# A change to a kernel

A Trainium2 kernel in raw Bass. Each change is traced through the code before it is run; then its result is given, and at the end why.

## The inputs

From the reference program:

~~~python
kernel_name = 'mk_adaln_d1_jaxref_r8_9ac680'
_drawn_inputs = setup_inputs
def setup_inputs(seed: int=0):
    np.random.seed(seed)
    _w = jnp.asarray
    def _L0_attn_setup():
        import jax, jax.numpy as jnp
        import numpy as np
        B, S, D = (1, 512, 128)
        H, W = (16, 64)
        HD = D // H
        key = jax.random.key(seed)
        k1, k2, k3 = jax.random.split(key, 3)
        x = jax.random.normal(k1, (B, S, D), dtype=jnp.float32)
        w_qkv = jax.random.normal(k2, (D, 3 * D), dtype=jnp.float32) * 0.02
        w_out = jax.random.normal(k3, (D, D), dtype=jnp.float32) * 0.02
        return {'x': x, 'w_qkv': w_qkv, 'w_out': w_out}
    _L0_attn_in = _L0_attn_setup()
    def _L0_ffn_setup():
        import jax, jax.numpy as jnp
        import numpy as np
        DIM = 128
        HID = 352
        E = 8
        TOPK = 2
        B, S = (4, 128)
        key = jax.random.key(seed)
        k_x, k_g, k1, k2, k3 = jax.random.split(key, 5)
        scale_d = 1.0 / np.sqrt(DIM)
        scale_h = 1.0 / np.sqrt(HID)
        return {'x': jax.random.normal(k_x, (B, S, DIM), dtype=jnp.float32), 'Wg': jax.random.normal(k_g, (E, DIM), dtype=jnp.float32) * scale_d, 'W1': jax.random.normal(k1, (E, HID, DIM), dtype=jnp.float32) * scale_d, 'W3': jax.random.normal(k3, (E, HID, DIM), dtype=jnp.float32) * scale_d, 'W2': jax.random.normal(k2, (E, DIM, HID), dtype=jnp.float32) * scale_h}
    _L0_ffn_in = _L0_ffn_setup()
    _L0_c = _w((lambda *s: np.random.randn(*s).astype(np.float32) * 0.05)(8, 128))
    _L0_wmod = _w((lambda *s: np.random.randn(*s).astype(np.float32) * 0.05)(128, 6 * 128) * 128 ** (-0.5))
    _d = {'L0_attn_x': _L0_attn_in['x'], 'L0_attn_w_qkv': _L0_attn_in['w_qkv'], 'L0_attn_w_out': _L0_attn_in['w_out'], 'L0_ffn_Wg': _L0_ffn_in['Wg'], 'L0_ffn_W1': _L0_ffn_in['W1'], 'L0_ffn_W3': _L0_ffn_in['W3'], 'L0_ffn_W2': _L0_ffn_in['W2'], 'L0_c': _L0_c, 'L0_wmod': _L0_wmod}
    _x0 = _d['L0_attn_x']
    _d['L0_attn_x'] = jax.random.normal(jax.random.fold_in(jax.random.key(seed), 1), (8, 256, 128), dtype=_x0.dtype)
    del _x0
    return _d
def setup_inputs(seed=0):
    import zlib
    import numpy as np
    out = dict(_drawn_inputs(seed))
    spreads = {}
    factors = {'L0_attn_w_qkv': 8.0, 'L0_attn_w_out': 8.0}
    for name, (base, spread) in spreads.items():
        noise = np.random.default_rng([zlib.crc32(name.encode()), seed]).standard_normal(out[name].shape)
        drawn = base * np.exp(spread * noise) if base else spread * noise
        out[name] = jnp.asarray(drawn.astype(out[name].dtype))
    for name, factor in factors.items():
        out[name] = (out[name] * factor).astype(out[name].dtype)
    return out
~~~

## The kernel

This version passes the check below. Parts that the changes do not touch are left out, as marked.

~~~python
from contextlib import ExitStack
import concourse.bass as bass
from concourse import mybir
F32 = mybir.dt.float32
BF16 = mybir.dt.bfloat16
I32 = mybir.dt.int32
U32 = mybir.dt.uint32
ALU = mybir.AluOpType
ACT = mybir.ActivationFunctionType
AX_X = mybir.AxisListType.X
P = 128
B, S, D = 8, 256, 128
H, W = 16, 64
HD = D // H
E, TOPK, HID = 8, 2, 352
EPS = 1e-5
NT = B * S // P
TOKENS = B * S
# ... lines 19 to 22 left out
N_EARLY = (COUNTED * TOPK * S - E * (P - 1)) // P
# ... lines 24 to 30 left out
WE = 2 * HID + KT * D
LANE = 40
WIN = W + S
# ... lines 34 to 40 stand in the diff
def _columns(table, names):
    at = 0
    for name, n in names:
        table[name] = (at, at + n)
        at += n
    return at
N_CF = _columns(CF, [("ident", P), ("headmask", H), ("iota8", E), ("base8", E), ("tokid", 2 * NT),
# ... lines 48 to 54 stand in the diff
    mod_rows = nc.dram_tensor("mod_rows", [B, 4 * D], F32, kind="Internal").ap()
    with ExitStack() as ctx:
        def sb(name, shape, dt=F32):
            return ctx.enter_context(nc.sbuf_tensor(name, shape, dt))
        def sem(name):
            return ctx.enter_context(nc.semaphore(name))
        pairs = [ctx.enter_context(nc.psum_tensor(f"pair{i}", [P, 1024], F32)) for i in range(4)]
        bank = [pairs[i // 2][:, (i % 2) * 512:(i % 2) * 512 + 512] for i in range(8)]
        X, Y, Z = pairs[0], pairs[1], pairs[2]
        Z0, Z1, M0, M1 = bank[4], bank[5], bank[6], bank[7]
        S_BANKS = (bank[0], bank[1], bank[2], bank[3])
        F_BANKS = (bank[0], bank[1], bank[4], bank[5])
        XT_BANK, H1_BANK, H3_BANK = bank[2], (bank[3], bank[0]), (bank[7], bank[1])
# ... lines 68 to 70 left out
        cb_sb = sb("cb_sb", [P, CB_USED], BF16)
        ct_sb = sb("ct_sb", [P, B])
        wqkv_sb = sb("wqkv_sb", [P, 3 * D])
# ... lines 74 to 79 stand in the diff
        idle = sb("idle", [P, 512], BF16)
        mod_t = sb("mod_t", [P, 2 * B])
        mod_s = sb("mod_s", [B, 4 * D])
        mod_a = sb("mod_a", [B, 2, D])
# ... lines 84 to 97 stand in the diff
        k_sb = [sb(f"k_sb{i}", [P, WIN]) for i in range(2)]
        v_lane = [sb(f"v_lane{i}", [P, 4 * H, LANE]) for i in range(2)]
        nd = sb("nd", [P, 4, 4, 32])
# ... lines 101 to 107 stand in the diff
        stats2 = sb("stats2", [P, 2, 6])
        mv2 = sb("mv2", [P, 2, 2])
        veps2 = sb("veps2", [P, 2])
# ... lines 111 to 159 left out
            return cr_sb[:, a:z]
        def cb_(name):
            a, z = CB[name]
# ... lines 163 to 175 stand in the diff
            return x_all[:, t, :]
        ld_c = sem("ld_c")
        ld_x0 = sem("ld_x0")
# ... lines 179 to 181 left out
        ld_b = sem("ld_b")
# ... lines 183 to 190 left out
        mod_t_ready = sem("mod_t_ready")
        mod_mm = sem("mod_mm")
        mod_done = sem("mod_done")
# ... lines 194 to 200 stand in the diff
        rest_ready = sem("rest_ready")
        nd_ready = sem("nd_ready")
        t_done = sem("t_done")
        negt_ready = sem("negt_ready")
# ... lines 205 to 214 left out
        qk_done = sem("qk_done")
# ... lines 216 to 220 left out
        kz_done = sem("kz_done")
        v_done = sem("v_done")
        v_copied = sem("v_copied")
        rt_done = sem("rt_done")
        sums_inverted = sem("sums_inverted")
# ... lines 226 to 229 left out
        y_done = sem("y_done")
        x2_ready = sem("x2_ready")
# ... lines 232 to 241 left out
        sc8_ready = sem("sc8_ready")
        top8_ready = sem("top8_ready")
        ix8_ready = sem("ix8_ready")
        hot1_ready = sem("hot1_ready")
        hot_ready = sem("hot_ready")
        hot2_ready = sem("hot2_ready")
        prefix_done = sem("prefix_done")
        junk_ready = sem("junk_ready")
# ... lines 250 to 285 left out
        def finish_part(eng, i):
            part = slice(PART * i, PART * i + PART)
            gb = mod(i, 3).unsqueeze(1).to_broadcast([P, PART, D])
# ... lines 289 to 317 left out
        def _(sp):
            xv = x.rearrange("b (a p) d -> p (b a) d", p=P)
            sp.dma_start(x_all[:, 0:4, :], xv[:, 0:4, :]).then_inc(ld_x0, 16)
            sp.dma_start(ct_sb[:, :], c_t).then_inc(ld_c, 16)
            sp.dma_start(wmod_sb[:, 0:2 * D], wmod[:, 0:2 * D]).then_inc(ld_c, 16)
            sp.dma_start(cf_sb[:, :], cf).then_inc(ld_f, 16)
# ... lines 324 to 329 stand in the diff
                sp.dma_start(wout_sb[64 * r:64 * r + 64, :], wv[r]).then_inc(ld_o, 16)
            sp.dma_start(wg_sb[:, :], wg_t).then_inc(ld_o, 16)
            sp.dma_start(cr_sb[:, :], cr).then_inc(ld_o, 16)
            sp.wait_ge(mod_done, 1)
            sp.dma_start(mod_rows, mod_s[:, :]).then_inc(mod_out, 16)
            sp.wait_ge(mod_out, 16)
            sp.dma_start(mod_bc[:, :], mod_rows.rearrange("b n -> (b n)").partition_broadcast(P)).then_inc(mod_in, 16)
            sp.dma_start(we_sb[:, :], we).then_inc(ld_e, 16)
            def load(s, r):
                if after(s, 4):
                    sp.wait_ge(xt_done, s - 3)
                    sp.wait_ge(ix_ready, s - 3)
                row = sp.value_load(table[0:1, bass.ds(s, 1)], min_val=0, max_val=N_ROWS - P)
                sp.dma_start(xt_in[r][:, :], routed[bass.ds(row, P), :]).then_inc(xt_loaded[r], 16)
            sp.wait_ge(table_ready, 1)
            for r in range(2):
                sp.wait_ge(scattered[r], 16 + 64 * ((COUNTED + 1 - r) // 2))
            for s in range(N_EARLY - 1):
                load(s, s % 4)
            sp.wait_ge(ends_ready, 1)
            sp_pads = [e for e in range(E) if e not in ACT_PADS]
            for e in sp_pads:
                pad(sp, e, padded[0])
            load(N_EARLY - 1, (N_EARLY - 1) % 4)
            sp.wait_ge(table_ready, 2)
            sp.wait_ge(padded[0], 16 * len(sp_pads))
            sp.wait_ge(padded[1], 16 * len(ACT_PADS))
            for r in scattered:
                sp.wait_ge(r, 16 + 64 * (B // 2))
            n_fours = late_fours(sp)
            with sp.Fori(N_EARLY // 4, n_fours + N_EARLY // 4) as k:
                for r in range(4):
                    load(k * 4 + r, r)
            for r in range(4):
                sp.wait_ge(y_out[r], n_fours * 16 + 4 * N_EARLY)
            rv = ranked.rearrange("(t p k) d -> p t (k d)", k=TOPK, p=P)
            for i in range(PARTS):
                part = slice(PART * i, PART * (i + 1))
                sp.dma_start(fin_y[:, part, :, :].rearrange("p t k d -> p t (k d)"),
                             rv[:, part, :]).then_inc(fin_in[i], 16)
            ov = out.rearrange("b (a p) d -> p (b a) d", p=P)
            for i in range(PARTS):
                part = slice(PART * i, PART * (i + 1))
                sp.wait_ge(part_done[i], 1)
                sp.dma_start(ov[:, part, :], fin_b[:, part, :]).then_inc(fin_out, 16)
            sp.wait_ge(fin_out, 16 * PARTS)
        @block.tensor
        def _(pe):
            mm = pe.matmul
            def warm_up(n):
                for _ in range(n):
                    mm(bank[2], idle[:, 0:P], idle[:, :], start=True, stop=True)
            def norm_t(b, m):
                pe.wait_ge(normed_ready, b + 1)
                pe.transpose(m[:, 0:P], normed[:, 0, :], ident)
# ... lines 385 to 395 stand in the diff
                b, pair = g // 2, g % 2
                par = b % 2
                if g >= 2:
# ... lines 399 to 411 stand in the diff
                elif pair == 0:
                    pe.wait_ge(k_copied, b + 1)
                    pe.wait_ge(km_pool, b)
# ... lines 415 to 421 stand in the diff
            def neg_max_t(g):
                pe.wait_ge(nd_ready, g + 1)
                for quad in range(4):
                    last = mm(M1[:, quad * P:quad * P + P], nd_high[:, quad, :, :, 1].rearrange("p j i -> p (j i)"), ident_b, start=True, stop=True)
                last.then_inc(t_done, 1)
            def scores_t(g):
                b, pair = g // 2, g % 2
                par = b % 2
                pe.wait_ge(negt_ready, g + 1)
# ... lines 431 to 442 left out
                for j in range(4):
                    mm(F_BANKS[j], group(ones_b, j), group(negt, j), start=True, stop=False, skip_group_check=True)
                for a in range(2):
                    c = 2 * pair + a
                    for j in range(4):
# ... lines 448 to 458 stand in the diff
                par = b % 2
                pe.wait_ge(exp_z, g + 1)
                pe.wait_ge(v_copied, b + 1)
                for quad in range(4):
                    for a in range(2):
                        c = 2 * pair + a
                        at = (quad // 2) * P + a * W
                        low = HD * (1 - quad % 2)
                        for j in range(4):
                            last = mm(group(Z0, j)[:, at:at + W], v_lane[par][:, c * H + 4 * j + quad, low:low + 32],
                                      pt[:, j, quad * P + a * W:quad * P + a * W + W], start=(quad == 0 and a == 0),
                                      stop=(quad % 2 == 1), skip_group_check=True)
# ... lines 471 to 483 stand in the diff
                for p in range(2):
                    last = pe.transpose(m[:, p * P:(p + 1) * P], o_n[:, p, :], ident)
                last.then_inc(ont_done, 1)
            def out_project(e, m):
                pe.wait_ge(ont_copied, e + 1)
                pe.wait_ge(woutg_ready, e + 1)
                for p in range(2):
                    last = mm(m[:, p * D:(p + 1) * D], on_t[:, p, :], wout_g[:, :], start=True, stop=True,
                              skip_group_check=True)
                last.then_inc(y_done, 1)
            def h2_transpose(e, m):
                pe.wait_ge(h2_ready, e + 1)
# ... lines 496 to 502 stand in the diff
                    at = GATE_AT + p * E
                    last = mm(m[:, at:at + E], h2_t[:, p, :], wg_sb[:, :], start=True, stop=True,
                              skip_group_check=True)
                last.then_inc(gate_done, 1)
            def prefix(e, m):
                pe.wait_ge(hot_ready, e + 1)
                for p in range(2):
                    at = m[:, PREFIX_AT + p * E:PREFIX_AT + (p + 1) * E]
                    mm(at, cb_("before"), hot_b[:, p, :], start=True, stop=False, skip_group_check=True)
                    if p:
                        mm(at, ones_b, hot_b[:, 0, :], start=False, stop=False, skip_group_check=True)
                    last = mm(at, ones_b, hot_sum[:, :], start=False, stop=True, skip_group_check=True)
                last.then_inc(prefix_done, 1)
            def count(m):
                mm(m[:, 0:E], ones_b, hot_sum[:, :], start=True, stop=True).then_inc(count_done, 1)
            def period0(b):
                if 1 <= b < B:
                    scores(2 * b + 1)
                if b >= 2:
                    pe.wait_ge(exp_z, 2 * b)
                    h2_transpose(b - 2, Z1)
                if 1 <= b < B - 1:
# ... lines 525 to 532 stand in the diff
                if b == B - 1:
                    pe.wait_ge(rows_ready, COUNTED)
                    count(M1)
                if b + 1 < B:
# ... lines 537 to 543 stand in the diff
                    if b + 1 < B:
# ... lines 545 to 550 stand in the diff
                    pe.wait_ge(max_y, 2)
                    warm_up(WARM[3])
                if b + 1 < B:
                    scores(2 * b + 2)
                if b >= 1:
# ... lines 556 to 573 stand in the diff
            warm_up(WARM[0])
            pe.wait_ge(ld_c, 32)
            pe.wait_ge(silu_done, 1)
            mm(Z0[:, 0:B], wmod_sb[:, D:2 * D], silu_c[:, :], start=True, stop=True)
            mm(Z0[:, B:2 * B], wmod_sb[:, 0:D], silu_c[:, :], start=True, stop=True).then_inc(mod_t_mm, 1)
            warm_up(WARM[1])
            pe.wait_ge(ld_m, 16)
            mm(Z1[0:B, :], silu_c[:, :], wmod_sb[:, 2 * D:6 * D], start=True, stop=True).then_inc(mod_mm, 1)
            pe.wait_ge(ld_f, 16)
            norm_t(0, M0)
            warm_up(WARM[2])
# ... lines 585 to 594 stand in the diff
            project_qk(1)
            scores(1)
            pe.wait_ge(v_copied, 1)
# ... lines 598 to 609 left out
            def step(s, r, stages, aside):
                if "h" in stages:
                    n = (r + 1) % 2
                    pe.wait_ge(xt_copied, s + 2)
                    mm(H1_BANK[n][:, 0:HID], x_t[n][:, :], weights((r + 1) % 4, 0, HID), start=True,
                       stop=True).then_inc(h1_done, 1)
                    mm(H3_BANK[n][:, 0:HID], x_t[n][:, :], weights((r + 1) % 4, HID, HID), start=True,
                       stop=True).then_inc(h3_done, 1)
                aside("mid")
                if "t" in stages:
                    pe.wait_ge(gated_ready, s + 1)
                    for k in range(KT):
                        last = pe.transpose(GT_BANK[r % 2][:, k * P:(k + 1) * P],
                                            gated[r % 2][:, k * P:(k + 1) * P], ident)
                    last.then_inc(gt_done, 1)
                if "x" in stages:
# ... lines 626 to 631 left out
                    pe.transpose(XT_BANK[:, 0:P], xt_in[q][:, 0:D], ident).then_inc(xt_done, 1)
                if "y" in stages:
# ... lines 634 to 637 left out
                    for k in range(KT):
                        last = mm(Y_BANK[:, 0:D], gated_t[n][:, k * P:(k + 1) * P],
                                  weights((r - 1) % 4, 2 * HID + k * D, D), start=(k == 0), stop=(k == KT - 1))
                    last.then_inc(ye_done, 1)
                aside("end")
            def aside(i, at):
# ... lines 644 to 649 stand in the diff
                        prefix(B - 1, XT_BANK)
                        pe.wait_ge(rows_ready, B - 1)
                        pe.wait_ge(hot2_ready, B)
                        count_all(XT_BANK)
                if at == "before x":
# ... lines 655 to 658 left out
                    if i == 3:
                        pe.wait_ge(x2_ready, B)
                        pe.wait_ge(junk_ready, B - 1)
                    if i == 5:
                        pe.wait_ge(sc8_ready, B)
                    if i == 6:
                        pe.wait_ge(junk_ready, B)
                        pe.wait_ge(count_read, 2)
                if at == "end":
# ... lines 668 to 671 left out
                    if i == 2:
                        prefix(B - 2, XT_BANK)
                        out_project(B - 1, XT_BANK)
                    if i == 4:
                        h2_transpose(B - 1, XT_BANK)
            def count_all(m):
                at = m[:, 0:E]
                mm(at, ones_b, hot_sum[:, :], start=True, stop=False, skip_group_check=True)
                mm(at, ones_b, hot_2[:, :], start=False, stop=True, skip_group_check=True).then_inc(count_done, 1)
            over_slots(pe, step, aside)
        @block.scalar
        def _(act):
            act.wait_ge(ld_c, 32)
            act.activation(silu_c[:, :], ct_sb[:, :], ACT.Silu).then_inc(silu_done, 1)
            act.activation(warm[:, :], ct_sb[:, 0:1], ACT.Exp)
            def modulate(b, m):
# ... lines 688 to 694 stand in the diff
                act.wait_ge(qk_done, b + 1)
                if b >= 1:
                    act.wait_ge(qm_ready, b)
                    act.wait_ge(s_done, 2 * b)
                act.activation(q_sb[:, :], M0[:, 0:S], ACT.Copy, scale=float(HD) ** -0.5).then_inc(q_copied, 1)
                act.copy(k_to[:, 0:W], M0[:, S:S + 1].to_broadcast([P, W]))
                act.copy(k_to[:, W:WIN], M0[:, S:2 * S]).then_inc(k_copied, 1)
            def copy_v(b):
# ... lines 703 to 710 stand in the diff
                act.activation(pt[:, 2 * half:2 * half + 2, :].rearrange("p j k -> p (j k)"), src[:, :],
                               ACT.Exp).then_inc(done, 1)
            def copy_neg_max(g):
                act.wait_ge(t_done, g + 1)
                act.copy(negt[:, :], M1).then_inc(negt_ready, 1)
            def copy_output(g):
# ... lines 717 to 719 left out
                act.copy(o_sb[:, g % 2, :, :].rearrange("p r q -> p (r q)"), Z0[:, 0:2 * P]).then_inc(o_copied, 1)
            def copy_on_t(e, m):
                act.wait_ge(ont_done, e + 1)
                act.copy(on_t[:, :, :].rearrange("p a d -> p (a d)"), m[:, 0:2 * P]).then_inc(ont_copied, 1)
            def copy_pay(e):
                act.wait_ge(h2_ready, e + 1)
                act.copy(pay[e % 2][:, :, 1, 0:D], pay[e % 2][:, :, 0, 0:D]).then_inc(pay_ready, 1)
            def copy_h2t(e, m):
                act.wait_ge(h2t_done, e + 1)
                act.copy(h2_t[:, :, :].rearrange("p a d -> p (a d)"), m[:, 0:2 * P]).then_inc(h2t_copied, 1)
            def period0(b):
                if b >= 2:
                    copy_h2t(b - 2, Z1)
                if b + 1 < B:
                    copy_qk(b + 1)
                if b >= 1:
                    copy_output(2 * b - 1)
                if b + 1 < B:
# ... lines 738 to 745 stand in the diff
                copy_output(2 * b)
                if b >= 2:
# ... lines 748 to 756 stand in the diff
            act.wait_ge(zeroed, 1)
            act.wait_ge(ld_f, 16)
            modulate(0, M0)
            copy_qk(0)
            copy_v(0)
            modulate(1, Z0)
# ... lines 763 to 772 left out
            def step(s, r, stages, aside):
# ... lines 774 to 776 left out
                if "x" in stages:
# ... lines 778 to 780 left out
                    act.copy(x_t[r % 2][:, :], XT_BANK[:, 0:P]).then_inc(xt_copied, 1)
                if "y" in stages:
# ... lines 783 to 786 left out
                    act.copy(y_sb[q][:, :], Y_BANK[:, 0:D]).then_inc(ye_copied, 1)
                aside("end")
            def aside(i, at):
                if at == "mid":
                    if i == 2:
                        copy_on_t(B - 1, XT_BANK)
                if at == "end":
                    if i == 0:
                        exp_to(G - 1, 1)
# ... lines 796 to 799 left out
                    if i == 4:
                        copy_h2t(B - 1, XT_BANK)
# ... lines 802 to 816 left out
        def _(dve):
            links = [0]
            def link(ins):
                links[0] += 1
# ... lines 821 to 827 stand in the diff
            last.then_inc(zeroed, 1)
            def norm_stats(t, n):
                for i in range(t, t + n):
# ... lines 831 to 846 left out
            def neg_max(g):
# ... lines 848 to 850 left out
                for half, (src, done) in enumerate(((X, max_x), (Y, max_y))):
                    dve.tensor_reduce(nd[:, :, 2 * half:2 * half + 2, 0].rearrange("p s j -> p j s"),
# ... lines 853 to 856 left out
                                  ALU.subtract).then_inc(rest_ready, 1)
                dve.wait_ge(rest_ready, g + 1)
                dve.tensor_tensor(nd[:, :, :, 2], nd[:, :, :, 1], nd_high[:, :, :, 1, 1],
# ... lines 860 to 871 stand in the diff
                x2 = x_all[:, 2 * e:2 * e + 2, :]
                dve.tensor_tensor(x2, m[:, 0:2 * D].rearrange("p (a d) -> p a d", a=2), x2, ALU.add).then_inc(x2_ready, 1)
            def stats_2(e):
# ... lines 875 to 891 left out
            def modulate_2(e):
# ... lines 893 to 898 left out
                for p in range(2):
                    last = dve.scalar_tensor_tensor(out=pay[par][:, p, 0, 0:D], in0=centred[:, p, :],
# ... lines 901 to 911 stand in the diff
                last.then_inc(top8_ready, 1)
                dve.wait_ge(top8_ready, e + 1)
                for p in range(2):
                    last = dve.max_index(ix8[:, p, :], top8[:, p, :], sc8[:, p, :])
                last.then_inc(ix8_ready, 1)
                dve.tensor_copy(top_v[:, 2 * e:2 * e + 2, :], top8[:, :, 0:TOPK])
                dve.wait_ge(ix8_ready, e + 1)
                dve.tensor_tensor(hot[:, :, :, :], ix8[:, :, 0:TOPK].unsqueeze(3).to_broadcast([P, 2, TOPK, E]),
                                  cf_("iota8").unsqueeze(1).unsqueeze(1).to_broadcast([P, 2, TOPK, E]),
                                  ALU.is_equal).then_inc(hot1_ready, 1)
                dve.wait_ge(hot1_ready, e + 1)
                dve.tensor_tensor(hot_b[:, :, :], hot[:, :, 0, :], hot[:, :, 1, :], ALU.add).then_inc(hot_ready, 1)
                dve.wait_ge(hot_ready, e + 1)
                dve.tensor_tensor(hot_2[:, :], hot_b[:, 0, :], hot_b[:, 1, :], ALU.add).then_inc(hot2_ready, 1)
            def place_rows(e, m):
                dve.wait_ge(prefix_done, e + 1)
                dve.tensor_tensor(junk[:, :, :, :], hot[:, :, :, :],
                                  m[:, PREFIX_AT:PREFIX_AT + 2 * E].rearrange("p (a e) -> p a e", a=2).unsqueeze(2)
                                  .to_broadcast([P, 2, TOPK, E]), ALU.mult).then_inc(junk_ready, 1)
            def choose_rows(e):
                dve.wait_ge(hot2_ready, e + 1)
                dve.tensor_tensor(hot_sum[:, :], hot_sum[:, :], hot_2[:, :], ALU.add)
                dve.wait_ge(junk_ready, e + 1)
                with nc.allow_low_precision(reason="one term of a sum is not zero, and whole"):
# ... lines 936 to 940 left out
            def table_tiles(early):
# ... lines 942 to 944 left out
                link(dve.tensor_tensor(cmp_e[:, :, :], n_e[:, :].unsqueeze(2).to_broadcast([1, E, NT]),
# ... lines 946 to 949 left out
            def table_sums(early):
                link(dve.tensor_tensor(cum_m[:, :, :], cr_("tri8").rearrange("p (e f) -> p e f", e=E),
                                       tiles_e[:, :].unsqueeze(1).to_broadcast([1, E, E]), ALU.mult))
                dve.tensor_tensor(jump[:, :], cr_("region") if early else hop[:, :], tiles_e[:, :], ALU.subtract)
                link(dve.tensor_reduce(cum_e[:, :], cum_m[:, :, :], AX_X, ALU.add))
            def table_passed(n):
                slots = cr_("slot").rearrange("p (s e) -> p s e", e=E)[:, 0:n, :]
                link(dve.tensor_tensor(ge[:, 0:n, :], slots, cum_e[:, :].unsqueeze(1).to_broadcast([1, n, E]), ALU.is_ge))
                dve.tensor_reduce(slot_e[:, 0:n], ge[:, 0:n, :], AX_X, ALU.add)
                link(dve.tensor_tensor(ge_t[:, 0:n, :], ge[:, 0:n, :], jump[:, :].unsqueeze(1).to_broadcast([1, n, E]),
# ... lines 960 to 980 left out
            dve.tensor_scalar(mod_t[:, 0:B], Z0[:, 0:B], 1.0, None, ALU.add)
            dve.tensor_copy(mod_t[:, B:2 * B], Z0[:, B:2 * B]).then_inc(mod_t_ready, 1)
            norm(0, 1)
            dve.wait_ge(mod_mm, 1)
            gates = Z1[0:B, :].rearrange("b (k d) -> b k d", k=4)[:, 0:4:3, :]
            mod_g = mod_s[:, :].rearrange("b (k d) -> b k d", k=4)[:, 0:4:3, :]
            dve.tensor_scalar(mod_s[:, D:2 * D], Z1[0:B, 2 * D:3 * D], 1.0, None, ALU.add)
            link(dve.tensor_scalar(mod_a[:, :, :], gates, -1.0, None, ALU.mult))
            norm(1, 1)
            dve.tensor_copy(mod_s[:, 2 * D:3 * D], Z1[0:B, D:2 * D])
            link(dve.tensor_tensor(mod_b[:, :, :], mod_a[:, :, :], gates, ALU.max))
            dve.wait_ge(quad_ready, 1)
            dve.wait_ge(kz_done, 1)
            dve.tensor_tensor(km[0][:, :, 0:W], Z0[:, 0:1].unsqueeze(1).to_broadcast([P, 4, W]),
                              quadmask[:, :].unsqueeze(2).to_broadcast([P, 4, W]), ALU.mult)
            dve.tensor_tensor(km[0][:, :, W:WIN], Z0[:, 0:S].unsqueeze(1).to_broadcast([P, 4, S]),
                              quadmask[:, :].unsqueeze(2).to_broadcast([P, 4, S]), ALU.mult).then_inc(km_dve, 1)
            dve.wait_ge(zeroed, 1)
            neg_max(0)
            link(dve.tensor_scalar(mod_b[:, :, :], mod_b[:, :, :], 0.25, None, ALU.max))
# ... lines 1001 to 1007 stand in the diff
            dve.wait_ge(ld_o, 64)
            dve.wait_ge(ld_x, 16)
            def period0(b):
                if b < B:
# ... lines 1012 to 1027 stand in the diff
                if b == 0:
                    norm_stats(8, 4)
                    dve.wait_ge(mod_in, 16)
                if b == B - 1:
                    table_tiles(True)
                    table_sums(True)
                    table_passed(N_EARLY)
                    table_rows(N_EARLY, 0)
# ... lines 1036 to 1042 stand in the diff
                    choose_rows(b - 2)
                if b >= 1:
                    aggregate_2(b - 1)
# ... lines 1046 to 1053 left out
            def rank_weights():
                dve.wait_ge(ex_ready, 2)
                link(dve.tensor_scalar(exd[:, :], ex[:, :], 1.0, None, ALU.add))
                link(dve.reciprocal(w_hi[:, :], exd[:, :]))
                dve.tensor_tensor(w_lo[:, :], ex[:, :], w_hi[:, :], ALU.mult).then_inc(w_ready, 1)
            def aside(i, at):
# ... lines 1060 to 1062 left out
                if i == 3:
                    if at == "a":
                        add_residual(B - 1, XT_BANK)
                        place_rows(B - 2, XT_BANK)
# ... lines 1067 to 1072 left out
                if i == 4:
                    if at == "a":
                        centre_2(B - 1)
# ... lines 1076 to 1082 stand in the diff
                        place_rows(B - 1, XT_BANK)
                        dve.wait_ge(count_read, 2)
                        dve.tensor_copy(table[:, 2 * N_SLOTS:2 * N_SLOTS + E], ends[:, :]).then_inc(ends_ready, 1)
# ... lines 1086 to 1136 left out
        def _(pool):
            slots = counter(pool, "slots")
            def zero_lanes(i):
                v = v_lane[i]
                pool.memset(v[:, :, :].rearrange("p h e -> p (h e)"), 0.0).then_inc(lanes_zeroed, 1)
                pool.wait_ge(lanes_zeroed, 3 * i + 1)
                pool.memset(v[:, :, 3 * HD:4 * HD], 1.0).then_inc(lanes_zeroed, 1)
                pool.wait_ge(lanes_zeroed, 3 * i + 2)
                pool.memset(v[0:W, 0:H, 3 * HD:4 * HD], 0.0).then_inc(lanes_zeroed, 1)
            def inv_std(count, t, n):
                pool.wait_ge(var_ready, count)
                pool.tensor_tensor(rstd[:, t:t + n], veps[:, t:t + n], cf_("half")[:, 0:n], ALU.pow).then_inc(rstd_ready, 1)
            def inv_std2(e):
                pool.wait_ge(var2_ready, e + 1)
                pool.tensor_tensor(rstd2[:, :], veps2[:, :], cf_("half")[:, 0:2], ALU.pow).then_inc(rstd2_ready, 1)
# ... lines 1152 to 1155 left out
            def mask_q(b):
# ... lines 1157 to 1159 left out
                pool.tensor_tensor(qm[b % 2][:, :, :], q_sb[:, :].unsqueeze(1).to_broadcast([P, 4, S]),
                                   quadmask[:, :].unsqueeze(2).to_broadcast([P, 4, S]),
                                   ALU.mult).then_inc(qm_ready, 1)
            def mask_k(b):
# ... lines 1164 to 1168 left out
                pool.tensor_tensor(km[b % 2][:, :, :], k_sb[b % 2][:, :].unsqueeze(1).to_broadcast([P, 4, WIN]),
                                   quadmask[:, :].unsqueeze(2).to_broadcast([P, 4, WIN]),
# ... lines 1171 to 1175 left out
                for k in range(TOPK):
                    at = bass.IndirectOffsetOnAxis(ap=row_u[e % 2][:, 2 * p + k:2 * p + k + 1], axis=0)
                    pool.indirect_dma_start(routed[:, :], at, pay[e % 2][:, p, k, :], None).then_inc(scattered[e % 2], 16)
# ... lines 1179 to 1188 stand in the diff
            mask_q(0)
            pool.wait_ge(ld_o, 64)
            for p in range(2):
                pool.dma_start(routed[E * REGION + p * W:E * REGION + (p + 1) * W, :],
                               cf_("padrow", W)).then_inc(scattered[p], 16)
# ... lines 1194 to 1242 left out
def constants():
# ... lines 1244 to 1247 left out
    put("ident", np.eye(P))
    put("headmask", row // HD == np.arange(H))
# ... lines 1250 to 1253 left out
    put("half", -0.5)
# ... lines 1255 to 1262 left out
    put = lambda name, a: g.__setitem__((slice(None), slice(*CB[name])), np.reshape(a, (P, -1)))
    put("ident", np.eye(P))
# ... lines 1265 to 1267 left out
    late = np.where(np.arange(W) > row % W, MASKED, 0.0)
    put("late", np.repeat(late[:, None], 4, 1))
    put("none", np.full((P, 4 * W), MASKED))
    return f, v, g.astype(mybir.dt.np(BF16))
def kernel(L0_attn_x, L0_attn_w_qkv, L0_attn_w_out, L0_ffn_Wg, L0_ffn_W1, L0_ffn_W3, L0_ffn_W2, L0_c, L0_wmod):
# ... lines 1273 to 1282 left out
    arrays = {
        "x": a(L0_attn_x), "c_t": a(np.asarray(L0_c).T), "wqkv": a(L0_attn_w_qkv), "wout": a(L0_attn_w_out),
        "wmod": a(L0_wmod), "wg_t": a(np.asarray(L0_ffn_Wg).T), "we": a(we), "cf": f, "cr": v, "cb": g,
# ... lines 1286 to 1289 left out
    out = nc.dram_tensor("out", [B, S, D], F32, kind="ExternalOutput").ap()
# ... lines 1291 to 1293 left out
~~~

## The check

Each version is built for the chip and then run in the instruction-level simulator with its race detector on. The run must end, and the outputs must be finite and agree with the reference within bounds. A version can fail by a data race, a semaphore race, a deadlock, NaN or inf, wrong values, a read of memory that it has not written, or a refusal by the build. The simulator fills memory that was never written with NaN and refuses most reads of bytes that still belong to an earlier tile.

## Change 1, to the kernel above

~~~diff
--- before.py
+++ after.py
@@ -34,7 +34,6 @@
 OUT_OF_RANGE = 1.0e6
 MASKED = -1.0e30
 G = 2 * B
-RCOLS = 72
 CF = {}
 CR = {}
 CB = {}
@@ -48,7 +47,7 @@
                      ("padrow", PAY), ("half", NT)])
 N_CR = _columns(CR, [("steps", E * NT), ("tri8", E * E), ("slot", N_LATE * E), ("region", E), ("fours", N_LATE // 4)])
 N_CB = _columns(CB, [("ident", P), ("before", P), ("ones", P), ("region", E), ("late", 4 * W), ("none", 4 * W)])
-CB_USED = CB["late"][0] + W
+CB_USED = CB["late"][0]
 def build(nc, x, c_t, wqkv, wout, wmod, wg_t, we, cf, cr, cb, out):
     routed = nc.dram_tensor("routed", [N_ROWS, PAY], F32, kind="Internal").ap()
     ranked = nc.dram_tensor("ranked", [TOPK * TOKENS, D], F32, kind="Internal").ap()
@@ -74,6 +73,7 @@
         wout_sb = sb("wout_sb", [P, D])
         wmod_sb = sb("wmod_sb", [P, 6 * D])
         wg_sb = sb("wg_sb", [P, E])
+        late32 = sb("late32", [P, W + 32], BF16)
         we_sb = sb("we_sb", [P, E * WE])
         silu_c = sb("silu_c", [P, B])
         warm = sb("warm", [P, 1])
@@ -84,14 +84,13 @@
         mod_b = sb("mod_b", [B, 2, D])
         mod_bc = sb("mod_bc", [P, B * 4 * D])
         quadmask = sb("quadmask", [P, 4])
-        perm_o = sb("perm_o", [P, RCOLS])
         x_all = sb("x_all", [P, NT, D])
         stats = sb("stats", [P, NT, 6])
         mv = sb("mv", [P, NT * 2])
         veps = sb("veps", [P, NT])
         rstd = sb("rstd", [P, NT])
         normed = sb("normed", [P, 2, D])
-        h_t = sb("h_t", [P, WIN])
+        h_t = sb("h_t", [P, S])
         q_sb = sb("q_sb", [P, S])
         qm = [sb(f"qm{i}", [P, 4, S]) for i in range(2)]
         km = [sb(f"km{i}", [P, 4, WIN]) for i in range(2)]
@@ -101,7 +100,7 @@
         negt = sb("negt", [P, 512], BF16)
         pt = sb("pt", [P, 4, 512])
         o_sb = sb("o_sb", [P, 2, 2, P])
-        rden = sb("rden", [P, 4, 8])
+        rden = sb("rden", [P, 16, 2])
         o_n = sb("o_n", [P, 2, P])
         on_t = sb("on_t", [P, 2, P])
         wout_g = sb("wout_g", [P, D])
@@ -163,13 +162,10 @@
             return cb_sb[:, a:z]
         ident, ident_b, headmask = cf_("ident"), cb_("ident"), cf_("headmask")
         ones_b = cb_("ones")
-        late = cb_sb[:, CB["late"][0]:CB["late"][0] + W]
         nd_high = nd[:, :, :, :].rearrange("p s j i -> p (s j i)").bitcast(BF16).rearrange(
             "p (s j i h) -> p s j i h", s=4, j=4, h=2)
         def group(t, j):
             return t[32 * j:32 * j + 32]
-        def half(t, i):
-            return t[64 * i:64 * i + 64]
         def mod(b, which):
             return mod_bc[:, (b * 4 + which) * D:(b * 4 + which + 1) * D]
         def x_tile(t):
@@ -194,7 +190,6 @@
         zeroed = sem("zeroed")
         lanes_zeroed = sem("lanes_zeroed")
         quad_ready = sem("quad_ready")
-        perm_ready = sem("perm_ready")
         s_done = sem("s_done")
         max_x = sem("max_x")
         max_y = sem("max_y")
@@ -324,6 +319,10 @@
             sp.dma_start(wmod_sb[:, 2 * D:6 * D], wmod[:, 2 * D:6 * D]).then_inc(ld_m, 16)
             sp.dma_start(wqkv_sb[:, :], wqkv).then_inc(ld_w, 16)
             sp.dma_start(cb_sb[:, :], cb[:, 0:CB_USED]).then_inc(ld_b, 16)
+            la = CB["late"][0]
+            for j in range(4):
+                sp.dma_start(late32[32 * j:32 * j + 32, 0:W], cb[0:32, la:la + W]).then_inc(ld_b, 16)
+                sp.dma_start(late32[32 * j:32 * j + 32, W:W + 32], cb[32:64, la + 32:la + W]).then_inc(ld_b, 16)
             sp.dma_start(x_all[:, 4:NT, :], xv[:, 4:NT, :]).then_inc(ld_x, 16)
             wv = wout.rearrange("(j r e) n -> r j e n", j=4, r=2)
             for r in range(2):
@@ -385,11 +384,11 @@
                 pe.transpose(m[:, P:2 * P], normed[:, 1, :], ident).then_inc(nt_done, 1)
             def project_qk(b):
                 pe.wait_ge(ht_ready, b + 1)
-                mm(M0[:, 0:S], wqkv_sb[:, 0:D], h_t[:, W:WIN], start=True, stop=True)
-                mm(M0[:, S:2 * S], wqkv_sb[:, D:2 * D], h_t[:, W:WIN], start=True, stop=True).then_inc(qk_done, 1)
+                mm(M0[:, 0:S], wqkv_sb[:, 0:D], h_t[:, :], start=True, stop=True)
+                mm(M0[:, S:2 * S], wqkv_sb[:, D:2 * D], h_t[:, :], start=True, stop=True).then_inc(qk_done, 1)
             def project_v():
-                for c in range(4):
-                    last = mm(M1[:, c * P:(c + 1) * P], h_t[:, c * W:c * W + 2 * W], wqkv_sb[:, 2 * D:3 * D],
+                for t in range(2):
+                    last = mm(M1[:, t * P:(t + 1) * P], h_t[:, t * P:(t + 1) * P], wqkv_sb[:, 2 * D:3 * D],
                               start=True, stop=True)
                 last.then_inc(v_done, 1)
             def scores(g):
@@ -399,13 +398,16 @@
                     pe.wait_ge(exp_x, g - 1)
                 if g >= 1:
                     pe.wait_ge(max_y, g)
-                for n in range(2):
-                    for a in range(2):
-                        for i in range(2):
-                            sv = S_BANKS[2 * i + n].rearrange("p (s k) -> p s k", s=4)
-                            mm(half(sv, a)[:, :, W:2 * W], half(ident_b, i)[:, 64 * i:64 * i + 64],
-                               half(late, i).unsqueeze(1).to_broadcast([W, 4, W]), start=True, stop=False,
-                               skip_group_check=True)
+                late = late32[:, 0:W].unsqueeze(1).to_broadcast([P, 4, W])
+                later = late32[:, W:W + 32].unsqueeze(1).to_broadcast([P, 4, 32])
+                for a in range(2):
+                    for j in range(4):
+                        sv = S_BANKS[j].rearrange("p (s k) -> p s k", s=4)
+                        one = group(ident_b, j)[:, 32 * j:32 * j + 32]
+                        mm(sv[64 * a:64 * a + 32, :, W:2 * W], one, group(late, j), start=True, stop=False,
+                           skip_group_check=True)
+                        mm(sv[64 * a + 32:64 * a + 64, :, W + 32:2 * W], one, group(later, j), start=True, stop=False,
+                           skip_group_check=True)
                 if g == 0:
                     pe.wait_ge(q_copied, 1)
                     pe.wait_ge(km_dve, 1)
@@ -415,7 +417,7 @@
                 for a in range(2):
                     c = 2 * pair + a
                     for j in range(4):
-                        last = mm(half(S_BANKS[j], a), group(q_sb, j)[:, c * W:c * W + W],
+                        last = mm(S_BANKS[j][64 * a:64 * a + 64, :], group(q_sb, j)[:, c * W:c * W + W],
                                   group(km[par], j)[:, :, c * W:c * W + 2 * W], start=False, stop=True,
                                   skip_group_check=True)
                 last.then_inc(s_done, 1)
@@ -448,11 +450,16 @@
                         fv = F_BANKS[j].rearrange("p (s q) -> p s q", s=4)
                         mm(fv[:, :, a * W:(a + 1) * W], group(k_sb[par], j)[:, c * W:c * W + 2 * W],
                            group(qm[par], j)[:, :, c * W:(c + 1) * W], start=False, stop=False, skip_group_check=True)
-                for n in range(2):
-                    for i in range(2):
-                        fv = F_BANKS[2 * i + n].rearrange("p (s q) -> p s q", s=8)
-                        one = half(ident_b, i)[:, 64 * i:64 * i + 64].unsqueeze(1).to_broadcast([W, 8, W])
-                        last = mm(half(fv, 1), half(late, i), one, start=False, stop=True, skip_group_check=True)
+                for j in range(4):
+                    one = group(ident_b, j)[:, 32 * j:32 * j + 32].unsqueeze(1).to_broadcast([32, 8, 32])
+                    fv = F_BANKS[j].rearrange("p (s q) -> p s q", s=8)
+                    mm(fv[64:128, :, 0:32], group(late32, j)[:, 0:W], one, start=False, stop=False,
+                       skip_group_check=True)
+                for j in range(4):
+                    one = group(ident_b, j)[:, 32 * j:32 * j + 32].unsqueeze(1).to_broadcast([32, 8, 32])
+                    fv = F_BANKS[j].rearrange("p (s q) -> p s q", s=8)
+                    last = mm(fv[96:128, :, 32:64], group(late32, j)[:, W:W + 32], one, start=False, stop=True,
+                              skip_group_check=True)
                 last.then_inc(f_done, 1)
             def pv(g):
                 b, pair = g // 2, g % 2
@@ -471,13 +478,10 @@
                 last.then_inc(pv_done, 1)
             def output_t(e):
                 pe.wait_ge(o_copied, 2 * e + 2)
-                if e == 0:
-                    pe.wait_ge(perm_ready, 1)
                 for p in range(2):
                     for r in range(2):
-                        at = (2 * p + r) * RCOLS
-                        last = mm(M0[:, at:at + RCOLS], o_sb[:, p, r, :], perm_o[:, :], start=True, stop=True,
-                                  skip_group_check=True)
+                        at = (2 * p + r) * P
+                        last = pe.transpose(M0[:, at:at + P], o_sb[:, p, r, :], ident)
                 last.then_inc(rt_done, 1)
             def on_transpose(e, m):
                 pe.wait_ge(on_ready, e + 1)
@@ -496,7 +500,7 @@
                 for p in range(2):
                     last = pe.transpose(m[:, p * P:(p + 1) * P], pay[e % 2][:, p, 0, 0:D], ident)
                 last.then_inc(h2t_done, 1)
-            GATE_AT, PREFIX_AT = 4 * RCOLS, 2 * P
+            GATE_AT, PREFIX_AT = 2 * P + 2 * E, 2 * P
             def gate(e, m):
                 pe.wait_ge(h2t_copied, e + 1)
                 for p in range(2):
@@ -525,8 +529,11 @@
                     project_qk(b + 1)
                 if b >= 1:
                     pv(2 * b - 1)
+                if b < B:
+                    pe.wait_ge(negt_ready, 2 * b + 1)
+                if b >= 2:
+                    gate(b - 2, M1 if b < B else Z1)
                 if b + 1 < B:
-                    pe.wait_ge(negt_ready, 2 * b + 1)
                     project_v()
                 if b < B:
                     scores_t(2 * b)
@@ -537,7 +544,6 @@
                     pe.wait_ge(k_copied, b + 2)
                 if b >= 2:
                     pe.wait_ge(x2_ready, b - 1)
-                    gate(b - 2, M0)
                 if b >= 1:
                     output_t(b - 1)
                 if b < B:
@@ -545,6 +551,8 @@
                         pe.wait_ge(v_copied, b + 2)
                     else:
                         pe.wait_ge(count_read, 1)
+                    if b >= 2:
+                        pe.wait_ge(sc8_ready, b - 1)
                     neg_max_t(2 * b + 1)
             def period1(b):
                 if b == 0:
@@ -556,18 +564,17 @@
                     pe.wait_ge(exp_z, 2 * b + 1)
                     on_transpose(b - 1, Z1)
                 pv(2 * b)
-                if b >= 2:
-                    pe.wait_ge(sc8_ready, b - 1)
-                    prefix(b - 2, M0)
                 if b >= 1:
                     out_project(b - 1, M0)
                 scores_t(2 * b + 1)
+                if b >= 2:
+                    prefix(b - 2, M1)
                 if b >= 1:
                     pe.wait_ge(x2_ready, b)
+                if b + 2 < B:
+                    norm_t(b + 2, M0)
                 if b >= 2:
                     pe.wait_ge(junk_ready, b - 1)
-                if b + 2 < B:
-                    norm_t(b + 2, M0)
                 if b + 1 < B:
                     neg_max_t(2 * b + 2)
             pe.wait_ge(idle_ready, 1)
@@ -585,10 +592,10 @@
             pe.wait_ge(ld_w, 16)
             pe.wait_ge(ht_ready, 1)
             pe.wait_ge(mod_t_ready, 1)
-            mm(Z0[:, 0:S], wqkv_sb[:, D:2 * D], h_t[:, W:WIN], start=True, stop=True).then_inc(kz_done, 1)
+            mm(Z0[:, 0:S], wqkv_sb[:, D:2 * D], h_t[:, :], start=True, stop=True).then_inc(kz_done, 1)
             project_qk(0)
             project_v()
-            pe.wait_ge(ld_b, 16)
+            pe.wait_ge(ld_b, 16 * 9)
             scores(0)
             norm_t(1, Z0)
             pe.wait_ge(k_copied, 1)
@@ -644,6 +651,7 @@
                 if at == "mid":
                     if i == 2:
                         on_transpose(B - 1, XT_BANK)
+                        pe.wait_ge(sc8_ready, B - 1)
                     if i == 5:
                         gate(B - 1, XT_BANK)
                     if i == 6:
@@ -688,7 +696,7 @@
                 act.wait_ge(nt_done, b + 1)
                 if b >= 1:
                     act.wait_ge(v_done, b)
-                act.activation(h_t[:, W:WIN], m[:, 0:S], ACT.Identity, bias=mod_t[:, B + b:B + b + 1],
+                act.activation(h_t[:, :], m[:, 0:S], ACT.Identity, bias=mod_t[:, B + b:B + b + 1],
                                scale=mod_t[:, b:b + 1]).then_inc(ht_ready, 1)
             def copy_qk(b):
                 k_to = k_sb[b % 2]
@@ -703,8 +711,11 @@
                 act.wait_ge(v_done, b + 1)
                 if b < 2:
                     act.wait_ge(lanes_zeroed, 3 * b + 3)
-                act.copy(v_lane[b % 2][:, :, HD:2 * HD],
-                         M1.rearrange("p (h e) -> p h e", e=HD)).then_inc(v_copied, 1)
+                to = v_lane[b % 2][:, :, HD:2 * HD].rearrange("p (t n h) e -> p t n h e", t=2, n=2)
+                v = M1[:, 0:2 * P].rearrange("p (t h e) -> p t h e", t=2, e=HD)
+                act.copy(to[:, :, 1, :, :], v)
+                act.copy(to[W:2 * W, :, 0, :, :], v[0:W])
+                act.copy(to[0:W, 1, 0, :, :], v[W:2 * W, 0, :, :]).then_inc(v_copied, 1)
             def exp_to(g, half):
                 src, done = (X, exp_x) if half == 0 else (Z, exp_z)
                 act.wait_ge(f_done, g + 1)
@@ -738,8 +749,8 @@
                     copy_v(b + 1)
                 if b < B:
                     exp_to(2 * b, 0)
+                    exp_to(2 * b, 1)
                     copy_neg_max(2 * b + 1)
-                    exp_to(2 * b, 1)
             def period1(b):
                 if b >= 1:
                     copy_on_t(b - 1, Z1)
@@ -748,9 +759,8 @@
                     copy_pay(b - 2)
                 exp_to(2 * b + 1, 0)
                 if b + 1 < B:
+                    exp_to(2 * b + 1, 1)
                     copy_neg_max(2 * b + 2)
-                if b + 1 < B:
-                    exp_to(2 * b + 1, 1)
                 if b + 2 < B:
                     modulate(b + 2, M0)
             act.wait_ge(mod_t_ready, 1)
@@ -821,7 +831,6 @@
                 ins.then_inc(dve_link, 1)
                 dve.wait_ge(dve_link, links[0])
             dve.memset(idle[:, :], 0.0).then_inc(idle_ready, 1)
-            dve.memset(h_t[:, 0:W], 0.0)
             dve.memset(nd[:, :, :, :].rearrange("p s j i -> p (s j i)"), 0.0)
             for i in range(2):
                 last = dve.memset(gated[i][:, HID:HIDP], 0.0)
@@ -860,12 +869,11 @@
                                   ALU.subtract).then_inc(nd_ready, 1)
             def divide_output(e):
                 dve.wait_ge(rt_done, e + 1)
-                rv = M0[:, 0:4 * RCOLS].rearrange("p (x c) -> p x c", c=RCOLS)
-                dve.reciprocal(rden[:, :, :], rv[:, :, 64:RCOLS]).then_inc(sums_inverted, 1)
+                rv = M0.rearrange("p (x k d) -> p x k d", k=4, d=HD)
+                dve.reciprocal(rden[:, :, :], rv[:, :, 2:4, 0]).then_inc(sums_inverted, 1)
                 dve.wait_ge(sums_inverted, e + 1)
-                dve.tensor_tensor(o_n[:, :, :].rearrange("p a (r g d) -> p (a r) g d", r=2, g=8),
-                                  rv[:, :, 0:64].rearrange("p x (g d) -> p x g d", g=8),
-                                  rden[:, :, :].unsqueeze(3).to_broadcast([P, 4, 8, HD]),
+                dve.tensor_tensor(o_n[:, :, :].rearrange("p a (x k d) -> p (a x) k d", k=2, d=HD), rv[:, :, 0:2, :],
+                                  rden[:, :, :].unsqueeze(3).to_broadcast([P, 16, 2, HD]),
                                   ALU.mult).then_inc(on_ready, 1)
             def add_residual(e, m):
                 dve.wait_ge(y_done, e + 1)
@@ -901,11 +909,18 @@
                                                     scalar=rstd2[:, p:p + 1], in1=mod(e, 2), op0=ALU.mult,
                                                     op1=ALU.add)
                 last.then_inc(h2_ready, 1)
-            GATE_AT, PREFIX_AT = 4 * RCOLS, 2 * P
-            def choose_experts(e, m):
+            GATE_AT, PREFIX_AT = 2 * P + 2 * E, 2 * P
+            def read_gate(e, m):
                 dve.wait_ge(gate_done, e + 1)
+                if e + 4 <= B:
+                    dve.wait_ge(v_copied, e + 4)
+                if e >= 1:
+                    dve.wait_ge(hot1_ready, e)
                 dve.tensor_copy(sc8[:, :, :].rearrange("p a e -> p (a e)"),
                                 m[:, GATE_AT:GATE_AT + 2 * E]).then_inc(sc8_ready, 1)
+            def choose_experts(e):
+                if e >= 1:
+                    dve.wait_ge(junk_ready, e)
                 dve.wait_ge(sc8_ready, e + 1)
                 for p in range(2):
                     last = dve.max(top8[:, p, :], sc8[:, p, :])
@@ -1001,7 +1016,7 @@
             link(dve.tensor_scalar(mod_a[:, :, :], gates, 0.0, 2.0, ALU.is_ge, ALU.mult))
             dve.scalar_tensor_tensor(out=mod_g, in0=mod_a[:, :, :], scalar=-1.0, in1=mod_b[:, :, :], op0=ALU.add,
                                      op1=ALU.mult).then_inc(mod_done, 1)
-            dve.wait_ge(ld_b, 16)
+            dve.wait_ge(ld_b, 16 * 9)
             dve.tensor_copy(hot_sum[:, :], cb_("region"))
             dve.memset(taken[:, 0:1], 0.0)
             dve.memset(used[:, :], 0.0)
@@ -1012,16 +1027,19 @@
                     neg_max(2 * b + 1)
                 if b == B - 1:
                     read_counts(M1, 1)
-                if b >= 1:
-                    divide_output(b - 1)
-                if b >= 2:
-                    choose_experts(b - 2, M0)
                 if b == 0:
                     norm_stats(4, 4)
                 if b == 1:
                     norm_stats(12, 4)
                 if b + 2 < B:
                     norm(b + 2, 2 if b < 2 else 3 if b < 4 else 4)
+                if b == B:
+                    divide_output(b - 1)
+                if b >= 2:
+                    read_gate(b - 2, M1 if b < B else Z1)
+                    choose_experts(b - 2)
+                if 1 <= b < B:
+                    divide_output(b - 1)
             def period1(b):
                 if b + 1 < B:
                     neg_max(2 * b + 2)
@@ -1036,7 +1054,7 @@
                 if b >= 1:
                     add_residual(b - 1, M0)
                 if b >= 2:
-                    place_rows(b - 2, M0)
+                    place_rows(b - 2, M1)
                 if b >= 1:
                     stats_2(b - 1)
                 if b >= 2:
@@ -1076,7 +1094,8 @@
                     if at == "b":
                         modulate_2(B - 1)
                 if i == 5 and at == "b":
-                    choose_experts(B - 1, XT_BANK)
+                    read_gate(B - 1, XT_BANK)
+                    choose_experts(B - 1)
                 if i == 6:
                     if at == "b":
                         read_counts(XT_BANK, 2)
@@ -1179,10 +1198,6 @@
             zero_lanes(0)
             pool.wait_ge(ld_f, 16)
             inv_std(1, 0, 4)
-            block4 = ident.rearrange("p (j k d) -> p j k d", j=4, k=4)
-            pool.tensor_copy(perm_o[:, 0:64].rearrange("p (j k d) -> p j k d", j=4, k=2), block4[:, :, 0:2, :])
-            pool.tensor_copy(perm_o[:, 64:RCOLS].rearrange("p (j k) -> p j k", j=4),
-                             block4[:, :, 2:4, 0]).then_inc(perm_ready, 1)
             pool.wait_ge(quad_ready, 1)
             pool.wait_ge(normed_ready, 2)
             zero_lanes(1)
~~~

### Trace

1. Hunks in order.
 - `RCOLS` goes; `CB_USED` stops before `late`; `late32` [128, 96] bf16 is new. `perm_o` goes, `h_t` shrinks to [P, S], `rden` becomes [P, 16, 2]. `half`, the old `late` and `perm_ready` go.
 - SP: eight more DMAs on `ld_b`.
 - PE: `project_qk`, `project_v` (M1 columns 0:256), mask matmuls in `scores` and `scores_t`, `output_t` as transposes, `GATE_AT` = 272, gate and prefix moved to M1 or Z1, new waits.
 - ACT: `modulate`, `copy_v` in three copies, `exp_to(.., 1)` before `copy_neg_max`.
 - DVE: no `h_t` memset, new `divide_output`, `read_gate` split off, reordered periods.
 - Pool: `perm_o` building removed.

2. Loads. `ld_b` receives 1 + 4·2 = 9 increments of 16, and PE and DVE wait for `16 * 9`. An intermediate value would prove nothing with these nine DMAs in flight together on one semaphore, but the full total does. Rows 0..31 of `cb` at `la:la+W` hold MASKED where w > row; rows 32..63 at `la+32:la+W` hold the same triangle for w−32 > row−32. Every group of `late32` is written in columns 0:64 and 64:96, all 96 columns. DRAM `cb` still has the `late` columns. Any other wait on `ld_b` would be in lines left out.

3. Masks in `scores`. Bank `S_BANKS[j]` gets `one` from partitions 32j, so row tile j, and the score matmul uses `group(q_sb, j)`, also row tile j. Do different row tiles meet in one bank, which the Trainium skill's PSUM page says collides? No: one row tile per bank. The first mask writes partitions 64a..64a+31, columns 64:128 of each s; the second 64a+32..64a+63, columns 96:128. Both have `start=True`; does the second clear the first's bits? The zero region is bank × quadrant, and the quadrants differ. Columns unmasked in the second quadrant have clear bits, so `start=False` overwrites; masked columns add. Queries 32..63 against keys 0..31 need no mask. Output starts 0, 32, 64 and 96 are legal column tiles.

4. Masks in `scores_t`. The first yields fv[64+m, s, q] = late[q, m] for q in 0..31, m in 0..63. The second yields fv[96+m, s, 32+q] = late[32+q, 32+m]. Remaining pairs q ≥ 32, m < 32 are causal-legal. `ones_b` opened every element of the bank with `start=True`, so both accumulate. The increment sits on the last matmul, and matmuls complete in order.

5. `project_v` and `copy_v`. Tile t covers tokens 128t..128t+127. Window c starts at token 64(c−1), c = 2t+n.
 - c=1 and c=3 are tiles 0 and 1 whole: `to[:, :, 1, :, :]`.
 - c=0 partitions 64..127 are tokens 0..63, and c=2 partitions 64..127 are tokens 128..191: `to[W:2 * W, :, 0]` from `v[0:W]`.
 - c=2 partitions 0..63 are tokens 64..127: `v[W:2 * W, 0]`.
 - Who writes c=0 partitions 0..63? `zero_lanes` puts 0.0 there, and ACT waits `lanes_zeroed`; nothing overwrites it.

 The three outputs are disjoint; `v_copied` is on the last and ScalarE is strict FIFO. PSUM is read by ACT, which is legal, in three free dims. For reuse of `v_lane`, `pv(2b-1)` precedes `project_v` on PE, so `v_done` covers it. `h_t` has no padded reader left in the printed lines.

6. `output_t` and `divide_output`. `v_lane` offset 8 for even quads gives lanes 0..7 values and 16..23 ones; offset 0 for odd quads gives 8..15 and 24..31. After the transpose, column (2p+r)·128 + 32j + 8k + d has k=0,1 values and k=2,3 denominators. `rv` has x = (2p+r)·4+j, 16 of them, over exactly 512 columns. `o_n` column is r·64 + j·16 + k·8 + d, the old (r g d) order with g = 2j+k, so `wout` rows still match. One PSUM input and one SBUF input on DVE is legal. `ident` was already awaited by `ld_f`.

7. M0. `output_t` now fills all 512 columns. Before it, `copy_qk` is covered by `k_copied, b + 2` and the earlier residual by `x2_ready, b - 1`. At b=7 the last other readers were `modulate(7)` (ended before `project_qk(7)` through `ht_ready`) and `add_residual(5)` (`x2_ready` 6). `out_project` follows `on_transpose`, whose `on_ready` comes after the division. `norm_t` waits `x2_ready, b`. No gate or prefix shares M0 any longer.

8. M1 at b=2. PE waits `negt_ready` 5, so `copy_neg_max(4)` has read the bank. `gate(0, M1)` writes 272:288, then `project_v` writes 0:256 with `start=True`. Is the gate lost? Only bits clear; unwritten bytes keep data. Does DVE read while PE writes or ACT reads the bank? `read_gate(0)` waits `v_copied` 4, which is `copy_v(3)` done. `neg_max_t(5)` then waits `v_copied` 4 and `sc8_ready` 1. No overlap.

9. M1 at b=7. There is no `project_v`. `gate(5, M1)`, `scores_t(14)`, then `count(M1)`. `read_gate(5)` has no `v_copied` wait, as 5+4 > 8. Could it collide with `count`? On DVE `read_counts(M1, 1)` stands first, so the gate read follows the count. `read_counts` itself is left out, but it must take its data after `count_done`. `neg_max_t(15)` waits `count_read` 1 and `sc8_ready` 6.

10. Prefix in M1. `scores_t(2b+1)` waits `negt_ready` 2b+2, so ACT has left M1. Prefix writes 256:272, `place_rows(b-2, M1)` waits `prefix_done`, and `neg_max_t(2b+2)` waits `junk_ready, b - 1`. At b=7 the same wait still runs although no `neg_max_t` follows.

11. Cycles. In period0(b), DVE does `neg_max(2b+1)` and `norm`, then blocks in `read_gate` on `v_copied` b+2. That needs ACT: `copy_h2t`, `copy_qk`, `copy_output(2b-1)`, `copy_v`; and PE: `h2_transpose`, `project_qk`, `pv`, gate, `project_v`. None needs the later `divide_output`. `choose_experts(e)` waits `junk_ready` e from period1(b−1). ACT's moved exponentials wait `f_done`, issued before the matching `neg_max_t`. In period1, prefix needs `hot_ready` b−1, produced before `divide_output(b-1)`; DVE's later `place_rows` then gets it. No cycle.

12. The tail. At b=8, `gate(6, Z1)` waits `h2t_copied`, after ACT read Z1. DVE divides first, then reads the gate; PE issues gate before `output_t`, so both arrive. `sc8_ready, B - 1` in aside 2 follows `on_transpose`, which waits on the division, and `read_gate` comes straight after it. Whether a slot step writes bank 5 before that wait depends on `GT_BANK`, which is left out. In XT_BANK, prefix 256:272 and gate 272:288 do not meet, nor does 0:256.

13. `read_gate` overwriting `sc8`: `hot1_ready, e` follows `max_index` of the previous e. Overwriting `hot` and `hot_b`: `junk_ready, e` follows both `place_rows(e-1)` and, through `prefix_done`, PE's read.

14. Forecast. No fault is found in the printed lines. The riskiest new access is the gate read in M1 beside `project_v`; `dve.wait_ge(v_copied, e + 4)` closes it, and the count order closes b=7. What remains is the Z1 gate against the unseen slot banks, and any unseen `ld_b` wait. A pass is expected.

Verdict before the run: it passes the check (chance of passing: 82 in 100).

### Result

The version passed the check. It also gave the right result on a Trainium2 chip.

## Why change 1 passed

A near version failed with a data race:

~~~text
PsumBankConflict: PSUM bank conflict (core 0): DVE READ(pair3) and the earlier PE WRITE(pair3) both use PSUM bank 6, partitions 0-31, and nothing orders them: the earlier instruction is PE instruction #539 and engine DVE is only synchronized with PE instructions through #514.
Prior Instruction I-1142 :  PE Matmult out=[dt.float32@pair3_set+264:[[1024, 128], [1, 8]]] in=[dt.bfloat16@hot_sum_set:[[8, 128], [1, 8]], dt.bfloat16@cb_sb_set+256:[[392, 128], [1, 128]]] start_tensor_calc=False stop_tensor_calc=True tile_size=(128, 128) tile_position=(0, 0)  update:S[prefix_done]++1
[cut]
~~~

From that version to this one:

~~~diff
--- before.py
+++ after.py
@@ -569,9 +569,11 @@
                 scores_t(2 * b + 1)
                 if b >= 2:
-                    prefix(b - 2, M0)
+                    prefix(b - 2, M1)
                 if b >= 1:
                     pe.wait_ge(x2_ready, b)
                 if b + 2 < B:
                     norm_t(b + 2, M0)
+                if b >= 2:
+                    pe.wait_ge(junk_ready, b - 1)
                 if b + 1 < B:
                     neg_max_t(2 * b + 2)
@@ -1053,5 +1055,5 @@
                     add_residual(b - 1, M0)
                 if b >= 2:
-                    place_rows(b - 2, M0)
+                    place_rows(b - 2, M1)
                 if b >= 1:
                     stats_2(b - 1)
~~~

The easiest break is `prefix`, which now comes after `out_project` and `scores_t` on PE. In the near version it still wrote `M0`. The PE write in the message, `pair3_set+264`, 8 columns wide with `prefix_done`, is the last matmul of `prefix` for p = 1: `PREFIX_AT` 256 plus `E` 8, in bank 6. The DVE read is not named; it is likely `add_residual`, which reads `M0` after waiting on `y_done`. That increment belongs to `out_project`, now issued before `prefix`, so it cannot cover it. `place_rows` waits on `prefix_done` and so is ordered with this write.

In the kernel before change 1, `prefix(b - 2, M0)` stood ahead of `out_project`, and matmuls complete in order, so `y_done` covered the prefix too.

This version has `prefix(b - 2, M1)` and `place_rows(b - 2, M1)`, so `M0` holds no late PE write while the residual is read. In `M1`, `scores_t` first waits on `negt_ready` 2b+2, and `pe.wait_ge(junk_ready, b - 1)` keeps `neg_max_t(2b+2)` behind the DVE read.

The rule comes from the message and from the Trainium skill's PSUM page: two engines on one bank and quadrant must be ordered, even at disjoint columns.

The trace in hindsight. The forecast was right. Step 10 decided it, with step 7's "No gate or prefix shares M0 any longer". The trace did not say that `y_done` stops covering `prefix`, and step 14 ranked the gate read as riskier.

Step 7 is false in "the last other readers were `modulate(7)`": `divide_output(5)`, in period 0 of b = 6, reads `M0` later than `modulate(7)`, which belongs to period 1 of b = 5. It is ordered through `on_ready`, so the conclusion stands.

Step 9 guessed at `read_counts`, and step 12 left `GT_BANK` open; it did not name `Y_BANK`, whose bank is left out as well and on which its question about bank 5 also depends. The pass shows no conflict there in the simulated run, and the chip run gave the right result.

To carry over. When a PE write moves behind another in the same PSUM bank and quadrant, check that each reader there waits on an increment at or after the moved write, or that PE waits for that reader before the moved write, even where the columns differ.
